# New PE/ACT schedule: batches of eight units, a PSUM bank for transposes and MLP, a single Z bank, paced gathers

A Trainium2 kernel in raw Bass, reviewed for correctness before it was run.

## The reference

~~~python
import numpy as np
import jax
import jax.numpy as jnp
def _softmax(x, axis=-1):
    return jax.nn.softmax(x, axis=axis)
def _gelu(x):
    return jax.nn.gelu(x, approximate=True)
def _silu(x):
    return jax.nn.silu(x)
def _sigmoid(x):
    return jax.nn.sigmoid(x)
def _layernorm(x, axis=-1, eps=1e-05):
    m = jnp.mean(x, axis=axis, keepdims=True)
    v = jnp.var(x, axis=axis, keepdims=True)
    return (x - m) / jnp.sqrt(v + eps)
def _scatter_add(tgt, idx, src, axis=0):
    return tgt.at[idx].add(src)
def _segment_sum(src, seg, n):
    return jax.ops.segment_sum(src, seg, n)
kernel_name = 'mk_dlrm_tower_d1_rec_r8_325c94'
def setup_inputs(seed: int=0):
    np.random.seed(seed)
    _w = jnp.asarray
    def _rec_inputs():
        import jax
        import jax.numpy as jnp
        _tk = jax.random.key(seed)
        dense_ctx = jax.random.normal(jax.random.fold_in(_tk, 190), (2048, 16), jnp.float32)
        ids = jnp.stack([jax.random.randint(jax.random.fold_in(_tk, 200 + f), (2048,), 0, v, jnp.int32) for f, v in enumerate([12500, 1250, 1250, 125000, 1250, 12500, 125000, 1000, 1000, 125000, 12500, 1250, 12500, 1250, 1000, 1250, 1250, 1250, 1250, 1250, 1000, 1000, 1250, 1000, 1250, 12500, 12500, 1250, 1250, 12500, 1250, 1000, 1000, 1000, 1000, 1250, 1250, 1000, 1000, 1250])], axis=1)
        tbl_0 = 0.05 * jax.random.normal(jax.random.fold_in(_tk, 500 + 0), (12500, 64), jnp.float32)
        tbl_1 = 0.05 * jax.random.normal(jax.random.fold_in(_tk, 500 + 1), (1250, 64), jnp.float32)
        tbl_2 = 0.05 * jax.random.normal(jax.random.fold_in(_tk, 500 + 2), (1250, 64), jnp.float32)
        tbl_3 = 0.05 * jax.random.normal(jax.random.fold_in(_tk, 500 + 3), (125000, 64), jnp.float32)
        tbl_4 = 0.05 * jax.random.normal(jax.random.fold_in(_tk, 500 + 4), (1250, 64), jnp.float32)
        tbl_5 = 0.05 * jax.random.normal(jax.random.fold_in(_tk, 500 + 5), (12500, 64), jnp.float32)
        tbl_6 = 0.05 * jax.random.normal(jax.random.fold_in(_tk, 500 + 6), (125000, 64), jnp.float32)
        tbl_7 = 0.05 * jax.random.normal(jax.random.fold_in(_tk, 500 + 7), (1000, 64), jnp.float32)
        tbl_8 = 0.05 * jax.random.normal(jax.random.fold_in(_tk, 500 + 8), (1000, 64), jnp.float32)
        tbl_9 = 0.05 * jax.random.normal(jax.random.fold_in(_tk, 500 + 9), (125000, 64), jnp.float32)
        tbl_10 = 0.05 * jax.random.normal(jax.random.fold_in(_tk, 500 + 10), (12500, 64), jnp.float32)
        tbl_11 = 0.05 * jax.random.normal(jax.random.fold_in(_tk, 500 + 11), (1250, 64), jnp.float32)
        tbl_12 = 0.05 * jax.random.normal(jax.random.fold_in(_tk, 500 + 12), (12500, 64), jnp.float32)
        tbl_13 = 0.05 * jax.random.normal(jax.random.fold_in(_tk, 500 + 13), (1250, 64), jnp.float32)
        tbl_14 = 0.05 * jax.random.normal(jax.random.fold_in(_tk, 500 + 14), (1000, 64), jnp.float32)
        tbl_15 = 0.05 * jax.random.normal(jax.random.fold_in(_tk, 500 + 15), (1250, 64), jnp.float32)
        tbl_16 = 0.05 * jax.random.normal(jax.random.fold_in(_tk, 500 + 16), (1250, 64), jnp.float32)
        tbl_17 = 0.05 * jax.random.normal(jax.random.fold_in(_tk, 500 + 17), (1250, 64), jnp.float32)
        tbl_18 = 0.05 * jax.random.normal(jax.random.fold_in(_tk, 500 + 18), (1250, 64), jnp.float32)
        tbl_19 = 0.05 * jax.random.normal(jax.random.fold_in(_tk, 500 + 19), (1250, 64), jnp.float32)
        tbl_20 = 0.05 * jax.random.normal(jax.random.fold_in(_tk, 500 + 20), (1000, 64), jnp.float32)
        tbl_21 = 0.05 * jax.random.normal(jax.random.fold_in(_tk, 500 + 21), (1000, 64), jnp.float32)
        tbl_22 = 0.05 * jax.random.normal(jax.random.fold_in(_tk, 500 + 22), (1250, 64), jnp.float32)
        tbl_23 = 0.05 * jax.random.normal(jax.random.fold_in(_tk, 500 + 23), (1000, 64), jnp.float32)
        tbl_24 = 0.05 * jax.random.normal(jax.random.fold_in(_tk, 500 + 24), (1250, 64), jnp.float32)
        tbl_25 = 0.05 * jax.random.normal(jax.random.fold_in(_tk, 500 + 25), (12500, 64), jnp.float32)
        tbl_26 = 0.05 * jax.random.normal(jax.random.fold_in(_tk, 500 + 26), (12500, 64), jnp.float32)
        tbl_27 = 0.05 * jax.random.normal(jax.random.fold_in(_tk, 500 + 27), (1250, 64), jnp.float32)
        tbl_28 = 0.05 * jax.random.normal(jax.random.fold_in(_tk, 500 + 28), (1250, 64), jnp.float32)
        tbl_29 = 0.05 * jax.random.normal(jax.random.fold_in(_tk, 500 + 29), (12500, 64), jnp.float32)
        tbl_30 = 0.05 * jax.random.normal(jax.random.fold_in(_tk, 500 + 30), (1250, 64), jnp.float32)
        tbl_31 = 0.05 * jax.random.normal(jax.random.fold_in(_tk, 500 + 31), (1000, 64), jnp.float32)
        tbl_32 = 0.05 * jax.random.normal(jax.random.fold_in(_tk, 500 + 32), (1000, 64), jnp.float32)
        tbl_33 = 0.05 * jax.random.normal(jax.random.fold_in(_tk, 500 + 33), (1000, 64), jnp.float32)
        tbl_34 = 0.05 * jax.random.normal(jax.random.fold_in(_tk, 500 + 34), (1000, 64), jnp.float32)
        tbl_35 = 0.05 * jax.random.normal(jax.random.fold_in(_tk, 500 + 35), (1250, 64), jnp.float32)
        tbl_36 = 0.05 * jax.random.normal(jax.random.fold_in(_tk, 500 + 36), (1250, 64), jnp.float32)
        tbl_37 = 0.05 * jax.random.normal(jax.random.fold_in(_tk, 500 + 37), (1000, 64), jnp.float32)
        tbl_38 = 0.05 * jax.random.normal(jax.random.fold_in(_tk, 500 + 38), (1000, 64), jnp.float32)
        tbl_39 = 0.05 * jax.random.normal(jax.random.fold_in(_tk, 500 + 39), (1250, 64), jnp.float32)
        _rk = jax.random.fold_in(_tk, 7)
        W_top1 = 0.0354441 * jax.random.normal(jax.random.fold_in(_tk, 801), (796, 512), jnp.float32)
        W_top2 = 0.0441942 * jax.random.normal(jax.random.fold_in(_tk, 802), (512, 256), jnp.float32)
        W_top3 = 0.0625 * jax.random.normal(jax.random.fold_in(_tk, 803), (256, 1), jnp.float32)
        b_top1 = jnp.zeros((512,), jnp.float32)
        b_top2 = jnp.zeros((256,), jnp.float32)
        return (dense_ctx, ids, tbl_0, tbl_1, tbl_2, tbl_3, tbl_4, tbl_5, tbl_6, tbl_7, tbl_8, tbl_9, tbl_10, tbl_11, tbl_12, tbl_13, tbl_14, tbl_15, tbl_16, tbl_17, tbl_18, tbl_19, tbl_20, tbl_21, tbl_22, tbl_23, tbl_24, tbl_25, tbl_26, tbl_27, tbl_28, tbl_29, tbl_30, tbl_31, tbl_32, tbl_33, tbl_34, tbl_35, tbl_36, tbl_37, tbl_38, tbl_39, W_top1, b_top1, W_top2, b_top2, W_top3)
    dense_ctx, ids, tbl_0, tbl_1, tbl_2, tbl_3, tbl_4, tbl_5, tbl_6, tbl_7, tbl_8, tbl_9, tbl_10, tbl_11, tbl_12, tbl_13, tbl_14, tbl_15, tbl_16, tbl_17, tbl_18, tbl_19, tbl_20, tbl_21, tbl_22, tbl_23, tbl_24, tbl_25, tbl_26, tbl_27, tbl_28, tbl_29, tbl_30, tbl_31, tbl_32, tbl_33, tbl_34, tbl_35, tbl_36, tbl_37, tbl_38, tbl_39, W_top1, b_top1, W_top2, b_top2, W_top3 = _rec_inputs()
    def _L0_rec_setup():
        import jax, jax.numpy as jnp
        import numpy as np
        def _pair_indices(num_fields):
            i_idx, j_idx = np.triu_indices(num_fields, k=1)
            return (jnp.asarray(i_idx), jnp.asarray(j_idx))
        key = jax.random.key(seed)
        k1, k2 = jax.random.split(key)
        B, F, D = (256, 40, 64)
        P = F * (F - 1) // 2
        x = jax.random.normal(k1, (B, F, D), dtype=jnp.float32)
        W = jax.random.normal(k2, (P, D, D), dtype=jnp.float32) * (1.0 / np.sqrt(D))
        return {'x': x, 'W': W}
    _L0_rec_all = _L0_rec_setup()
    _L0_rec_in = {k: v for k, v in _L0_rec_all.items() if k in ('W',)}
    del _L0_rec_all
    return {'dense_ctx': dense_ctx, 'ids': ids, 'tbl_0': tbl_0, 'tbl_1': tbl_1, 'tbl_2': tbl_2, 'tbl_3': tbl_3, 'tbl_4': tbl_4, 'tbl_5': tbl_5, 'tbl_6': tbl_6, 'tbl_7': tbl_7, 'tbl_8': tbl_8, 'tbl_9': tbl_9, 'tbl_10': tbl_10, 'tbl_11': tbl_11, 'tbl_12': tbl_12, 'tbl_13': tbl_13, 'tbl_14': tbl_14, 'tbl_15': tbl_15, 'tbl_16': tbl_16, 'tbl_17': tbl_17, 'tbl_18': tbl_18, 'tbl_19': tbl_19, 'tbl_20': tbl_20, 'tbl_21': tbl_21, 'tbl_22': tbl_22, 'tbl_23': tbl_23, 'tbl_24': tbl_24, 'tbl_25': tbl_25, 'tbl_26': tbl_26, 'tbl_27': tbl_27, 'tbl_28': tbl_28, 'tbl_29': tbl_29, 'tbl_30': tbl_30, 'tbl_31': tbl_31, 'tbl_32': tbl_32, 'tbl_33': tbl_33, 'tbl_34': tbl_34, 'tbl_35': tbl_35, 'tbl_36': tbl_36, 'tbl_37': tbl_37, 'tbl_38': tbl_38, 'tbl_39': tbl_39, 'W_top1': W_top1, 'b_top1': b_top1, 'W_top2': W_top2, 'b_top2': b_top2, 'W_top3': W_top3, 'L0_rec_W': _L0_rec_in['W']}
def reference(dense_ctx, ids, tbl_0, tbl_1, tbl_2, tbl_3, tbl_4, tbl_5, tbl_6, tbl_7, tbl_8, tbl_9, tbl_10, tbl_11, tbl_12, tbl_13, tbl_14, tbl_15, tbl_16, tbl_17, tbl_18, tbl_19, tbl_20, tbl_21, tbl_22, tbl_23, tbl_24, tbl_25, tbl_26, tbl_27, tbl_28, tbl_29, tbl_30, tbl_31, tbl_32, tbl_33, tbl_34, tbl_35, tbl_36, tbl_37, tbl_38, tbl_39, W_top1, b_top1, W_top2, b_top2, W_top3, L0_rec_W):
    import jax
    import jax.numpy as jnp
    def _L0_rec_ref(x, W):
        import jax, jax.numpy as jnp
        import numpy as np
        def _pair_indices(num_fields):
            i_idx, j_idx = np.triu_indices(num_fields, k=1)
            return (jnp.asarray(i_idx), jnp.asarray(j_idx))
        B, F, D = x.shape
        i_idx, j_idx = _pair_indices(F)
        vi = x[:, i_idx, :]
        vj = x[:, j_idx, :]
        viW = jnp.einsum('bpd,pde->bpe', vi, W)
        out = jnp.einsum('bpe,bpe->bp', viW, vj)
        return out
    e = jnp.stack([tbl_0[ids[:, 0]], tbl_1[ids[:, 1]], tbl_2[ids[:, 2]], tbl_3[ids[:, 3]], tbl_4[ids[:, 4]], tbl_5[ids[:, 5]], tbl_6[ids[:, 6]], tbl_7[ids[:, 7]], tbl_8[ids[:, 8]], tbl_9[ids[:, 9]], tbl_10[ids[:, 10]], tbl_11[ids[:, 11]], tbl_12[ids[:, 12]], tbl_13[ids[:, 13]], tbl_14[ids[:, 14]], tbl_15[ids[:, 15]], tbl_16[ids[:, 16]], tbl_17[ids[:, 17]], tbl_18[ids[:, 18]], tbl_19[ids[:, 19]], tbl_20[ids[:, 20]], tbl_21[ids[:, 21]], tbl_22[ids[:, 22]], tbl_23[ids[:, 23]], tbl_24[ids[:, 24]], tbl_25[ids[:, 25]], tbl_26[ids[:, 26]], tbl_27[ids[:, 27]], tbl_28[ids[:, 28]], tbl_29[ids[:, 29]], tbl_30[ids[:, 30]], tbl_31[ids[:, 31]], tbl_32[ids[:, 32]], tbl_33[ids[:, 33]], tbl_34[ids[:, 34]], tbl_35[ids[:, 35]], tbl_36[ids[:, 36]], tbl_37[ids[:, 37]], tbl_38[ids[:, 38]], tbl_39[ids[:, 39]]], axis=1)
    z = _L0_rec_ref(e, L0_rec_W)
    z = z.reshape(z.shape[0], -1)
    h = jnp.concatenate([z, dense_ctx], axis=1)
    h = jnp.maximum(h @ W_top1 + b_top1, 0.0)
    h = jnp.maximum(h @ W_top2 + b_top2, 0.0)
    y = h @ W_top3
    return y
_drawn_inputs = setup_inputs
def setup_inputs(seed=0):
    import zlib
    import numpy as np
    out = dict(_drawn_inputs(seed))
    spreads = {'b_top1': (0.0, 0.1), 'b_top2': (0.0, 0.1)}
    factors = {}
    for name, (base, spread) in spreads.items():
        noise = np.random.default_rng([zlib.crc32(name.encode()), seed]).standard_normal(out[name].shape)
        drawn = base * np.exp(spread * noise) if base else spread * noise
        out[name] = jnp.asarray(drawn.astype(out[name].dtype))
    for name, factor in factors.items():
        out[name] = (out[name] * factor).astype(out[name].dtype)
    return out
~~~

## The kernel before

This version passed the check below.

~~~python
import concourse.bass as bass
import concourse.mybir as mybir
import numpy as np
from contextlib import ExitStack
B, F, D, DENSE = 2048, 40, 64, 16
N1, N2 = 512, 256
P128 = 128
GROUPS = 4
GB = B // GROUPS
TILES = GB // P128
PAIRS = F // 2
def unit_list():
    out = []
    for k in reversed(range(PAIRS)):
        out += [(k, jp) for jp in range(PAIRS - 1, k, -1)]
        if k % 2 == 0:
            out.append((k, k))
    return out
UNITS = unit_list()
NU = len(UNITS)
QUADS = NU // 2
ZT = 7
FIRST_QUADS = QUADS - 16 * (ZT - 1)
DENSE_ROW = 16
W_COLS = 2 * D
W_UNITS, W_SLOTS = 10, 3
W_LOADS = NU // W_UNITS
START = {}
for _n, (_k, _jp) in enumerate(UNITS):
    START.setdefault(_k, _n)
START[PAIRS - 1] = 0
def z_tile(q):
    return (0, q) if q < FIRST_QUADS else (1 + (q - FIRST_QUADS) // 16, (q - FIRST_QUADS) % 16)
def tile_end(t):
    return FIRST_QUADS + 16 * t
def z_place(block, half):
    tile, at = z_tile(block // 4)
    return 32 * (block % 4) + 2 * at + half, tile
def unit_pairs(n):
    k, jp = UNITS[n]
    if k == jp:
        return [(0, 1, 2 * k, 2 * k + 1, False), (1, 0, 2 * k + 2, 2 * k + 3, True)]
    return [(b, h, 2 * k + b, 2 * jp + h, False) for b in range(2) for h in range(2)]
def z_slot(g, t):
    return ZT if t == 0 and g % 2 else t
U_SLOTS, P_SLOTS, STAGE_SLOTS = 3, 12, 6
BATCH = 4
PACE = 6.4
MLP_STEPS = N1 // P128 + N2 // P128 + 1
TOTAL = GROUPS * NU
def tr_at(m):
    g, r = divmod(m, PAIRS)
    if g == 0:
        first = START[PAIRS - 1 - r]
        return first - 0.5 + 0.01 * r if r < 9 else min(first - 4.5, PACE * m - 16)
    return max(PACE * m - 14, (g - 1) * NU + 8) + 0.01 * r + 0.3
def red_at(q):
    batch = 2 * q // BATCH
    return min((batch + 2) * BATCH - 0.5 + 0.0001 * (q % BATCH), TOTAL - 0.4 + 0.0001 * q)
def mlp_at(g, m):
    at = red_at((g + 1) * QUADS - 1)
    if g == GROUPS - 1:
        return at + 0.01 * (m + 1)
    return at + (m + 1) * BATCH + 0.1 + (BATCH if m >= 4 else 0) + (BATCH if m == 6 else 0)
def pe_order():
    steps = [(tr_at(m), ("tr", *divmod(m, PAIRS))) for m in range(GROUPS * PAIRS)]
    steps += [(n, ("main", *divmod(n, NU))) for n in range(TOTAL)]
    steps += [(red_at(q), ("red", *divmod(q, QUADS))) for q in range(GROUPS * QUADS)]
    steps += [(mlp_at(g, m), ("mlp", g, m)) for g in range(GROUPS) for m in range(MLP_STEPS)]
    return [s for _, s in sorted(steps, key=lambda x: x[0])]
PE_STEPS = pe_order()
U_USES = [s for s in PE_STEPS if s[0] != "red"]
U_AT = {s: k for k, s in enumerate(U_USES)}
def act_order():
    steps = [(tr_at(m) + 0.001, ("v", *divmod(m, PAIRS))) for m in range(GROUPS * PAIRS)]
    steps += [(red_at(g * QUADS + tile_end(t) - 1) + 0.001, ("z", g, t)) for g in range(GROUPS) for t in range(ZT)]
    steps += [(mlp_at(g, m) + 0.001, ("mlp", g, m)) for g in range(GROUPS) for m in range(MLP_STEPS)]
    return [s for _, s in sorted(steps, key=lambda x: x[0])]
def build(nc, ids, tables, dense_t, w_units, w1, b1, w2, b2, w3, y):
    fp32, i32 = mybir.dt.float32, mybir.dt.int32
    ALU = mybir.AluOpType
    ACT = mybir.ActivationFunctionType
    ctx = ExitStack()
    with ctx:
        def sb(name, shape, dt=fp32):
            return ctx.enter_context(nc.sbuf_tensor(name, shape, dt))
        def sem(name):
            return ctx.enter_context(nc.semaphore(name))
        V = sb("V", [P128, 2, PAIRS, GB])
        wf = sb("wf", [P128, W_SLOTS, W_UNITS * W_COLS])
        P = sb("P", [P128, P_SLOTS, 2, GB])
        z = sb("z", [P128, ZT + 1, GB])
        w1s = sb("w1s", [P128, ZT, N1])
        w2s = sb("w2s", [P128, N1 // P128, N2])
        w3s = sb("w3s", [P128, N2 // P128])
        b1s = sb("b1s", [P128, N1 // P128])
        b2s = sb("b2s", [P128, N2 // P128])
        h1 = sb("h1", [P128, N1 // P128, GB])
        h2 = sb("h2", [P128, N2 // P128, GB])
        ys = sb("ys", [P128, GB])
        stage = sb("stage", [P128, STAGE_SLOTS, TILES, P128])
        idx = sb("idx", [P128, GROUPS * TILES, F], i32)
        ident = sb("ident", [P128, P128])
        sel = sb("sel", [P128, 62])
        Ups = ctx.enter_context(nc.psum_tensor("Ups", [P128, U_SLOTS, 2, GB], fp32))
        Zps = ctx.enter_context(nc.psum_tensor("Zps", [P128, 2, GB], fp32))
        idx_loaded = sem("idx_loaded")
        consts_loaded = sem("consts_loaded")
        ident_zeroed = sem("ident_zeroed")
        ident_ready = sem("ident_ready")
        sel_zeroed = sem("sel_zeroed")
        sel_ready = sem("sel_ready")
        gathered = [sem(f"gathered{n}") for n in range(STAGE_SLOTS)]
        wf_loaded = [sem(f"wf_loaded{n}") for n in range(W_SLOTS)]
        dense_loaded = sem("dense_loaded")
        tr_done = sem("tr_done")
        main_done = sem("main_done")
        red_done = sem("red_done")
        mlp_done = sem("mlp_done")
        mul_done = sem("mul_done")
        v_done = sem("v_done")
        z_done = sem("z_done")
        mlp_out = sem("mlp_out")
        y_written = sem("y_written")
        block = ctx.enter_context(nc.Block())
        def wait(eng, s, value):
            if value > 0:
                eng.wait_ge(s, value)
        @block.sync
        def _(sp):
            sp.dma_start(idx[:, :, :], ids).then_inc(idx_loaded, 16)
            for c in range(GROUPS * W_LOADS):
                if c == W_SLOTS:
                    for dst, src in (
                        (w1s[:, :, :], w1),
                        (w2s[:, :, :], w2.rearrange("(k p) n -> p k n", p=P128)),
                        (w3s[:, :], w3),
                        (b1s[:, :], b1),
                        (b2s[:, :], b2),
                    ):
                        sp.dma_start(dst, src).then_inc(consts_loaded, 16)
                wait(sp, main_done, (c - W_SLOTS + 1) * W_UNITS)
                x = c % W_LOADS
                sp.dma_start(wf[:, c % W_SLOTS, :], w_units[:, x * W_UNITS * W_COLS:(x + 1) * W_UNITS * W_COLS]
                             ).then_inc(wf_loaded[c % W_SLOTS], 16)
            sp.wait_ge(y_written, 16 * GROUPS)
        @block.gpsimd
        def _(pool):
            pool.memset(ident[:, :], 0.0).then_inc(ident_zeroed, 1)
            pool.wait_ge(ident_zeroed, 1)
            pool.affine_select(out=ident[:, :], in_=ident[:, :], compare_op=ALU.not_equal, fill=1.0, base=0,
                               pattern=[[-1, P128]], channel_multiplier=1).then_inc(ident_ready, 1)
            pool.wait_ge(idx_loaded, 16)
            for m in range(GROUPS * PAIRS):
                g, r = divmod(m, PAIRS)
                wait(pool, tr_done, m - STAGE_SLOTS + 1)
                for t in range(TILES):
                    for f in range(2):
                        field = 2 * (PAIRS - 1 - r) + f
                        pool.indirect_dma_start(
                            out=stage[:, m % STAGE_SLOTS, t, D * f:D * f + D], out_offset=None, in_=tables[field][:, :],
                            in_offset=bass.IndirectOffsetOnAxis(ap=idx[:, g * TILES + t, field:field + 1], axis=0),
                        ).then_inc(gathered[m % STAGE_SLOTS], 16)
        @block.scalar
        def _(act):
            for kind, g, x in act_order():
                if kind == "v":
                    m = g * PAIRS + x
                    slot = U_AT[("tr", g, x)] % U_SLOTS
                    act.wait_ge(tr_done, m + 1)
                    wait(act, mul_done, (g - 1) * NU)
                    act.copy(V[:, g % 2, PAIRS - 1 - x, :], Ups[:, slot, 0, :]).then_inc(v_done, 1)
                elif kind == "z":
                    act.wait_ge(red_done, g * QUADS + tile_end(x))
                    if g and x:
                        act.wait_ge(mlp_done, (g - 1) * MLP_STEPS + 4)
                    if g > 1 and not x:
                        act.wait_ge(mlp_done, (g - 2) * MLP_STEPS + 4)
                    act.copy(z[:, z_slot(g, x), :], Zps[:, (g * ZT + x) % 2, :]).then_inc(z_done, 1)
                    if x == 0:
                        act.wait_ge(z_done, g * ZT + 1)
                        act.dma_start(z[DENSE_ROW:DENSE_ROW + DENSE, z_slot(g, 0), :],
                                      dense_t[:, g * GB:(g + 1) * GB]).then_inc(dense_loaded, 16)
                else:
                    slot = U_AT[("mlp", g, x)] % U_SLOTS
                    if g == 0 and x == 0:
                        act.wait_ge(consts_loaded, 16 * 5)
                    act.wait_ge(mlp_done, g * MLP_STEPS + x + 1)
                    if x < 4:
                        act.activation(h1[:, x, :], Ups[:, slot, 0, :], ACT.Relu, bias=b1s[:, x:x + 1]
                                       ).then_inc(mlp_out, 1)
                    elif x < 6:
                        act.activation(h2[:, x - 4, :], Ups[:, slot, 0, :], ACT.Relu, bias=b2s[:, x - 4:x - 3]
                                       ).then_inc(mlp_out, 1)
                    else:
                        wait(act, y_written, 16 * g)
                        act.copy(ys[0:1, :], Ups[0:1, slot, 0, :]).then_inc(mlp_out, 1)
                        act.wait_ge(mlp_out, (g + 1) * MLP_STEPS)
                        act.dma_start(y[g * GB:(g + 1) * GB, :].rearrange("n o -> o n"), ys[0:1, :]
                                      ).then_inc(y_written, 16)
        @block.vector
        def _(dve):
            dve.memset(sel[:, :], 0.0).then_inc(sel_zeroed, 1)
            dve.wait_ge(sel_zeroed, 1)
            dve.memset(sel[0:D, 30:31], 1.0).then_inc(sel_ready, 1)
            dve.memset(sel[D:P128, 31:32], 1.0).then_inc(sel_ready, 1)
            for n in range(TOTAL):
                g, x = divmod(n, NU)
                k, jp = UNITS[x]
                slot = U_AT[("main", g, x)] % U_SLOTS
                if k == jp:
                    v = V[:, g % 2, k:k + 2, :]
                else:
                    v = V[:, g % 2, jp:jp + 1, :].to_broadcast([P128, 2, GB])
                dve.wait_ge(main_done, n + 1)
                wait(dve, red_done, (n - P_SLOTS) // 2 + 1)
                dve.tensor_tensor(P[:, n % P_SLOTS, :, :], Ups[:, slot, :, :], v, ALU.mult).then_inc(mul_done, 1)
        @block.tensor
        def _(pe):
            pe.wait_ge(ident_ready, 1)
            pe.wait_ge(sel_ready, 2)
            def wait_slot(step):
                k = U_AT[step] - U_SLOTS
                if k < 0:
                    return
                kind, g, x = U_USES[k]
                if kind == "main":
                    pe.wait_ge(mul_done, g * NU + x + 1)
                elif kind == "tr":
                    pe.wait_ge(v_done, g * PAIRS + x + 1)
                else:
                    pe.wait_ge(mlp_out, g * MLP_STEPS + x + 1)
            for step in PE_STEPS:
                kind, g, x = step
                if kind != "red":
                    wait_slot(step)
                    slot = U_AT[step] % U_SLOTS
                if kind == "tr":
                    m = g * PAIRS + x
                    pe.wait_ge(gathered[m % STAGE_SLOTS], 16 * 2 * TILES * (m // STAGE_SLOTS + 1))
                    for t in range(TILES):
                        last = pe.transpose(Ups[:, slot, 0, P128 * t:P128 * (t + 1)], stage[:, m % STAGE_SLOTS, t, :],
                                            ident[:, :])
                    last.then_inc(tr_done, 1)
                elif kind == "main":
                    n = g * NU + x
                    k, jp = UNITS[x]
                    c, u = divmod(n, W_UNITS)
                    if u == 0:
                        pe.wait_ge(wf_loaded[c % W_SLOTS], 16 * (c // W_SLOTS + 1))
                    pe.wait_ge(v_done, g * PAIRS + PAIRS - k)
                    for b in range(2):
                        rows = slice(D * b, D * b + D)
                        pair = k + 1 if b and k == jp else k
                        last = pe.matmul(Ups[:, slot, b, :], wf[rows, c % W_SLOTS, u * W_COLS:(u + 1) * W_COLS],
                                         V[rows, g % 2, pair, :], start=True, stop=True)
                    last.then_inc(main_done, 1)
                elif kind == "red":
                    tile, q = z_tile(x)
                    pe.wait_ge(mul_done, g * NU + 2 * x + 2)
                    if q == 0:
                        wait(pe, z_done, g * ZT + tile - 1)
                    for strip in range(4):
                        n = g * NU + 2 * x + strip // 2
                        last = pe.matmul(Zps[32 * strip:32 * strip + 32, (g * ZT + tile) % 2, :],
                                         sel[:, 30 - 2 * q:62 - 2 * q], P[:, n % P_SLOTS, strip % 2, :],
                                         start=q == 0, stop=x + 1 == tile_end(tile))
                    last.then_inc(red_done, 1)
                elif x < 4:
                    if x == 0:
                        pe.wait_ge(consts_loaded, 16 * 5)
                        pe.wait_ge(dense_loaded, 16 * (g + 1))
                    for k in range(ZT):
                        if x == 0 and k in (0, ZT - 1):
                            pe.wait_ge(z_done, g * ZT + (ZT if k else ZT - 1))
                        last = pe.matmul(Ups[:, slot, 0, :], w1s[:, k, P128 * x:P128 * (x + 1)], z[:, z_slot(g, k), :],
                                         start=k == 0, stop=k == ZT - 1)
                    last.then_inc(mlp_done, 1)
                elif x < 6:
                    for k in range(4):
                        if x == 4:
                            pe.wait_ge(mlp_out, g * MLP_STEPS + k + 1)
                        last = pe.matmul(Ups[:, slot, 0, :], w2s[:, k, P128 * (x - 4):P128 * (x - 3)], h1[:, k, :],
                                         start=k == 0, stop=k == 3)
                    last.then_inc(mlp_done, 1)
                else:
                    for k in range(2):
                        pe.wait_ge(mlp_out, g * MLP_STEPS + 5 + k)
                        last = pe.matmul(Ups[0:1, slot, 0, :], w3s[:, k:k + 1], h2[:, k, :], start=k == 0, stop=k == 1)
                    last.then_inc(mlp_done, 1)
def kernel(**inputs):
    import concourse.bacc as bacc
    from concourse.bass_utils import run_bass_kernel_spmd
    W = np.asarray(inputs["L0_rec_W"])
    W1 = np.asarray(inputs["W_top1"])
    first = {}
    for i in range(F):
        first[i] = sum(F - 1 - a for a in range(i))
    wu = np.zeros((2, D, NU, 2, D), W.dtype)
    w1 = np.zeros((P128, ZT, N1), W1.dtype)
    for n in range(NU):
        for block, half, i, j, turned in unit_pairs(n):
            pair = first[i] + j - i - 1
            wu[block, :, n, half, :] = W[pair].T if turned else W[pair]
            row, tile = z_place(2 * n + block, half)
            w1[row, tile] = W1[pair]
    pairs = F * (F - 1) // 2
    w1[DENSE_ROW:DENSE_ROW + DENSE, 0] = W1[pairs:]
    arrays = {
        "ids": np.ascontiguousarray(np.asarray(inputs["ids"]).reshape(B // P128, P128, F).transpose(1, 0, 2)),
        "dense_t": np.ascontiguousarray(np.asarray(inputs["dense_ctx"]).T),
        "w_units": wu.reshape(P128, NU * W_COLS),
        "w1": w1,
        "b1": np.ascontiguousarray(np.asarray(inputs["b_top1"]).reshape(-1, P128).T),
        "w2": np.ascontiguousarray(inputs["W_top2"]),
        "b2": np.ascontiguousarray(np.asarray(inputs["b_top2"]).reshape(-1, P128).T),
        "w3": np.ascontiguousarray(np.asarray(inputs["W_top3"]).reshape(-1, P128).T),
    }
    for f in range(F):
        arrays[f"tbl_{f}"] = np.ascontiguousarray(inputs[f"tbl_{f}"])
    nc = bacc.Bacc("TRN2", target_bir_lowering=False, num_devices=1)
    t = {k: nc.dram_tensor(k, a.shape, mybir.dt.from_np(a.dtype), kind="ExternalInput").ap()
         for k, a in arrays.items()}
    y = nc.dram_tensor("y", [B, 1], mybir.dt.float32, kind="ExternalOutput").ap()
    build(nc, t["ids"], [t[f"tbl_{f}"] for f in range(F)], t["dense_t"], t["w_units"], t["w1"], t["b1"],
          t["w2"], t["b2"], t["w3"], y)
    r = run_bass_kernel_spmd(nc, [arrays], core_ids=[0])
    return r.results[0]["y"]
~~~

## The change

The change gives the main products all three double-bank `Ups` slots and moves the transposes and MLP outputs to their own bank, `Tps`. `Zps` shrinks to one bank to pay for it. Transposes, reductions and MLP steps are grouped at boundaries of eight units so that the main matmuls run in longer uninterrupted stretches. The gathers of later groups are spread out against `mul_done`, which lets `stage` drop to five slots. The last group's MLP uses the idle `Ups` banks so that its layers need not take turns on one bank.

~~~diff
--- before.py
+++ after.py
@@ -42,40 +42,43 @@
         return [(0, 1, 2 * k, 2 * k + 1, False), (1, 0, 2 * k + 2, 2 * k + 3, True)]
     return [(b, h, 2 * k + b, 2 * jp + h, False) for b in range(2) for h in range(2)]
 def z_slot(g, t):
     return ZT if t == 0 and g % 2 else t
-U_SLOTS, P_SLOTS, STAGE_SLOTS = 3, 12, 6
-BATCH = 4
-PACE = 6.4
+U_SLOTS, P_SLOTS, STAGE_SLOTS = 3, 12, 5
+BATCH, LAG = 8, 4
 MLP_STEPS = N1 // P128 + N2 // P128 + 1
 TOTAL = GROUPS * NU
+RAMP_UNITS, UNITS_PER_PAIR, PAIR_LEAD = 112, 10, 18
+def boundary(n):
+    return n + (BATCH - 1 - n) % BATCH + 0.5
 def tr_at(m):
-    g, r = divmod(m, PAIRS)
-    if g == 0:
-        first = START[PAIRS - 1 - r]
-        return first - 0.5 + 0.01 * r if r < 9 else min(first - 4.5, PACE * m - 16)
-    return max(PACE * m - 14, (g - 1) * NU + 8) + 0.01 * r + 0.3
+    if m < PAIRS:
+        first = START[PAIRS - 1 - m]
+        return first - 0.5 + 0.01 * m if m < 9 else min(first - 4.5, 6.4 * m - 16)
+    return boundary(RAMP_UNITS + UNITS_PER_PAIR * (m - PAIRS) + PAIR_LEAD) + 0.0001 * (m % PAIRS)
+def gather_after(m, i):
+    if m < PAIRS:
+        return 0
+    return RAMP_UNITS + UNITS_PER_PAIR * (m - PAIRS) + i * UNITS_PER_PAIR // (2 * TILES)
 def red_at(q):
-    batch = 2 * q // BATCH
-    return min((batch + 2) * BATCH - 0.5 + 0.0001 * (q % BATCH), TOTAL - 0.4 + 0.0001 * q)
+    last = 2 * q + 1
+    return min(boundary(last + LAG), TOTAL - 0.4) + 0.01 + 0.00001 * q
 def mlp_at(g, m):
     at = red_at((g + 1) * QUADS - 1)
-    if g == GROUPS - 1:
-        return at + 0.01 * (m + 1)
-    return at + (m + 1) * BATCH + 0.1 + (BATCH if m >= 4 else 0) + (BATCH if m == 6 else 0)
+    return at + 0.01 * (m + 1) if g == GROUPS - 1 else int(at) + (m + 1 + (m >= 4) + (m == 6)) * BATCH + 0.6
 def pe_order():
     steps = [(tr_at(m), ("tr", *divmod(m, PAIRS))) for m in range(GROUPS * PAIRS)]
     steps += [(n, ("main", *divmod(n, NU))) for n in range(TOTAL)]
     steps += [(red_at(q), ("red", *divmod(q, QUADS))) for q in range(GROUPS * QUADS)]
     steps += [(mlp_at(g, m), ("mlp", g, m)) for g in range(GROUPS) for m in range(MLP_STEPS)]
     return [s for _, s in sorted(steps, key=lambda x: x[0])]
 PE_STEPS = pe_order()
-U_USES = [s for s in PE_STEPS if s[0] != "red"]
-U_AT = {s: k for k, s in enumerate(U_USES)}
+T_USES = [s for s in PE_STEPS if s[0] in ("tr", "mlp") and s[:2] != ("mlp", GROUPS - 1)]
+T_AT = {s: k for k, s in enumerate(T_USES)}
 def act_order():
-    steps = [(tr_at(m) + 0.001, ("v", *divmod(m, PAIRS))) for m in range(GROUPS * PAIRS)]
-    steps += [(red_at(g * QUADS + tile_end(t) - 1) + 0.001, ("z", g, t)) for g in range(GROUPS) for t in range(ZT)]
-    steps += [(mlp_at(g, m) + 0.001, ("mlp", g, m)) for g in range(GROUPS) for m in range(MLP_STEPS)]
+    steps = [(tr_at(m) + 0.000001, ("v", *divmod(m, PAIRS))) for m in range(GROUPS * PAIRS)]
+    steps += [(red_at(g * QUADS + tile_end(t) - 1) + 0.000001, ("z", g, t)) for g in range(GROUPS) for t in range(ZT)]
+    steps += [(mlp_at(g, m) + 0.000001, ("mlp", g, m)) for g in range(GROUPS) for m in range(MLP_STEPS)]
     return [s for _, s in sorted(steps, key=lambda x: x[0])]
 def build(nc, ids, tables, dense_t, w_units, w1, b1, w2, b2, w3, y):
     fp32, i32 = mybir.dt.float32, mybir.dt.int32
     ALU = mybir.AluOpType
@@ -102,9 +105,10 @@
         idx = sb("idx", [P128, GROUPS * TILES, F], i32)
         ident = sb("ident", [P128, P128])
         sel = sb("sel", [P128, 62])
         Ups = ctx.enter_context(nc.psum_tensor("Ups", [P128, U_SLOTS, 2, GB], fp32))
-        Zps = ctx.enter_context(nc.psum_tensor("Zps", [P128, 2, GB], fp32))
+        Tps = ctx.enter_context(nc.psum_tensor("Tps", [P128, GB], fp32))
+        Zps = ctx.enter_context(nc.psum_tensor("Zps", [P128, GB], fp32))
         idx_loaded = sem("idx_loaded")
         consts_loaded = sem("consts_loaded")
         ident_zeroed = sem("ident_zeroed")
         ident_ready = sem("ident_ready")
@@ -122,8 +126,10 @@
         z_done = sem("z_done")
         mlp_out = sem("mlp_out")
         y_written = sem("y_written")
         block = ctx.enter_context(nc.Block())
+        def mlp_bank(g, x):
+            return Ups[:, x // 2, x % 2, :] if g == GROUPS - 1 and x < 6 else Tps[:, :]
         def wait(eng, s, value):
             if value > 0:
                 eng.wait_ge(s, value)
         @block.sync
@@ -155,8 +161,9 @@
                 g, r = divmod(m, PAIRS)
                 wait(pool, tr_done, m - STAGE_SLOTS + 1)
                 for t in range(TILES):
                     for f in range(2):
+                        wait(pool, mul_done, gather_after(m, 2 * t + f))
                         field = 2 * (PAIRS - 1 - r) + f
                         pool.indirect_dma_start(
                             out=stage[:, m % STAGE_SLOTS, t, D * f:D * f + D], out_offset=None, in_=tables[field][:, :],
                             in_offset=bass.IndirectOffsetOnAxis(ap=idx[:, g * TILES + t, field:field + 1], axis=0),
@@ -165,37 +172,36 @@
         def _(act):
             for kind, g, x in act_order():
                 if kind == "v":
                     m = g * PAIRS + x
-                    slot = U_AT[("tr", g, x)] % U_SLOTS
                     act.wait_ge(tr_done, m + 1)
                     wait(act, mul_done, (g - 1) * NU)
-                    act.copy(V[:, g % 2, PAIRS - 1 - x, :], Ups[:, slot, 0, :]).then_inc(v_done, 1)
+                    act.copy(V[:, g % 2, PAIRS - 1 - x, :], Tps[:, :]).then_inc(v_done, 1)
                 elif kind == "z":
                     act.wait_ge(red_done, g * QUADS + tile_end(x))
                     if g and x:
                         act.wait_ge(mlp_done, (g - 1) * MLP_STEPS + 4)
                     if g > 1 and not x:
                         act.wait_ge(mlp_done, (g - 2) * MLP_STEPS + 4)
-                    act.copy(z[:, z_slot(g, x), :], Zps[:, (g * ZT + x) % 2, :]).then_inc(z_done, 1)
+                    act.copy(z[:, z_slot(g, x), :], Zps[:, :]).then_inc(z_done, 1)
                     if x == 0:
                         act.wait_ge(z_done, g * ZT + 1)
                         act.dma_start(z[DENSE_ROW:DENSE_ROW + DENSE, z_slot(g, 0), :],
                                       dense_t[:, g * GB:(g + 1) * GB]).then_inc(dense_loaded, 16)
                 else:
-                    slot = U_AT[("mlp", g, x)] % U_SLOTS
+                    out = mlp_bank(g, x)
                     if g == 0 and x == 0:
                         act.wait_ge(consts_loaded, 16 * 5)
                     act.wait_ge(mlp_done, g * MLP_STEPS + x + 1)
                     if x < 4:
-                        act.activation(h1[:, x, :], Ups[:, slot, 0, :], ACT.Relu, bias=b1s[:, x:x + 1]
+                        act.activation(h1[:, x, :], out, ACT.Relu, bias=b1s[:, x:x + 1]
                                        ).then_inc(mlp_out, 1)
                     elif x < 6:
-                        act.activation(h2[:, x - 4, :], Ups[:, slot, 0, :], ACT.Relu, bias=b2s[:, x - 4:x - 3]
+                        act.activation(h2[:, x - 4, :], out, ACT.Relu, bias=b2s[:, x - 4:x - 3]
                                        ).then_inc(mlp_out, 1)
                     else:
                         wait(act, y_written, 16 * g)
-                        act.copy(ys[0:1, :], Ups[0:1, slot, 0, :]).then_inc(mlp_out, 1)
+                        act.copy(ys[0:1, :], out[0:1, :]).then_inc(mlp_out, 1)
                         act.wait_ge(mlp_out, (g + 1) * MLP_STEPS)
                         act.dma_start(y[g * GB:(g + 1) * GB, :].rearrange("n o -> o n"), ys[0:1, :]
                                       ).then_inc(y_written, 16)
         @block.vector
@@ -206,9 +212,9 @@
             dve.memset(sel[D:P128, 31:32], 1.0).then_inc(sel_ready, 1)
             for n in range(TOTAL):
                 g, x = divmod(n, NU)
                 k, jp = UNITS[x]
-                slot = U_AT[("main", g, x)] % U_SLOTS
+                slot = n % U_SLOTS
                 if k == jp:
                     v = V[:, g % 2, k:k + 2, :]
                 else:
                     v = V[:, g % 2, jp:jp + 1, :].to_broadcast([P128, 2, GB])
@@ -218,76 +224,74 @@
         @block.tensor
         def _(pe):
             pe.wait_ge(ident_ready, 1)
             pe.wait_ge(sel_ready, 2)
-            def wait_slot(step):
-                k = U_AT[step] - U_SLOTS
-                if k < 0:
+            def wait_bank(step):
+                if T_AT[step] == 0:
                     return
-                kind, g, x = U_USES[k]
-                if kind == "main":
-                    pe.wait_ge(mul_done, g * NU + x + 1)
-                elif kind == "tr":
+                kind, g, x = T_USES[T_AT[step] - 1]
+                if kind == "tr":
                     pe.wait_ge(v_done, g * PAIRS + x + 1)
                 else:
                     pe.wait_ge(mlp_out, g * MLP_STEPS + x + 1)
             for step in PE_STEPS:
                 kind, g, x = step
-                if kind != "red":
-                    wait_slot(step)
-                    slot = U_AT[step] % U_SLOTS
+                if step in T_AT:
+                    wait_bank(step)
                 if kind == "tr":
                     m = g * PAIRS + x
                     pe.wait_ge(gathered[m % STAGE_SLOTS], 16 * 2 * TILES * (m // STAGE_SLOTS + 1))
                     for t in range(TILES):
-                        last = pe.transpose(Ups[:, slot, 0, P128 * t:P128 * (t + 1)], stage[:, m % STAGE_SLOTS, t, :],
+                        last = pe.transpose(Tps[:, P128 * t:P128 * (t + 1)], stage[:, m % STAGE_SLOTS, t, :],
                                             ident[:, :])
                     last.then_inc(tr_done, 1)
                 elif kind == "main":
                     n = g * NU + x
                     k, jp = UNITS[x]
                     c, u = divmod(n, W_UNITS)
+                    wait(pe, mul_done, n - U_SLOTS + 1)
                     if u == 0:
                         pe.wait_ge(wf_loaded[c % W_SLOTS], 16 * (c // W_SLOTS + 1))
                     pe.wait_ge(v_done, g * PAIRS + PAIRS - k)
                     for b in range(2):
                         rows = slice(D * b, D * b + D)
                         pair = k + 1 if b and k == jp else k
-                        last = pe.matmul(Ups[:, slot, b, :], wf[rows, c % W_SLOTS, u * W_COLS:(u + 1) * W_COLS],
+                        last = pe.matmul(Ups[:, n % U_SLOTS, b, :], wf[rows, c % W_SLOTS, u * W_COLS:(u + 1) * W_COLS],
                                          V[rows, g % 2, pair, :], start=True, stop=True)
                     last.then_inc(main_done, 1)
                 elif kind == "red":
                     tile, q = z_tile(x)
                     pe.wait_ge(mul_done, g * NU + 2 * x + 2)
                     if q == 0:
-                        wait(pe, z_done, g * ZT + tile - 1)
+                        wait(pe, z_done, g * ZT + tile)
                     for strip in range(4):
                         n = g * NU + 2 * x + strip // 2
-                        last = pe.matmul(Zps[32 * strip:32 * strip + 32, (g * ZT + tile) % 2, :],
+                        last = pe.matmul(Zps[32 * strip:32 * strip + 32, :],
                                          sel[:, 30 - 2 * q:62 - 2 * q], P[:, n % P_SLOTS, strip % 2, :],
                                          start=q == 0, stop=x + 1 == tile_end(tile))
                     last.then_inc(red_done, 1)
                 elif x < 4:
+                    out = mlp_bank(g, x)
                     if x == 0:
                         pe.wait_ge(consts_loaded, 16 * 5)
                         pe.wait_ge(dense_loaded, 16 * (g + 1))
                     for k in range(ZT):
                         if x == 0 and k in (0, ZT - 1):
                             pe.wait_ge(z_done, g * ZT + (ZT if k else ZT - 1))
-                        last = pe.matmul(Ups[:, slot, 0, :], w1s[:, k, P128 * x:P128 * (x + 1)], z[:, z_slot(g, k), :],
+                        last = pe.matmul(out, w1s[:, k, P128 * x:P128 * (x + 1)], z[:, z_slot(g, k), :],
                                          start=k == 0, stop=k == ZT - 1)
                     last.then_inc(mlp_done, 1)
                 elif x < 6:
                     for k in range(4):
                         if x == 4:
                             pe.wait_ge(mlp_out, g * MLP_STEPS + k + 1)
-                        last = pe.matmul(Ups[:, slot, 0, :], w2s[:, k, P128 * (x - 4):P128 * (x - 3)], h1[:, k, :],
+                        last = pe.matmul(mlp_bank(g, x), w2s[:, k, P128 * (x - 4):P128 * (x - 3)], h1[:, k, :],
                                          start=k == 0, stop=k == 3)
                     last.then_inc(mlp_done, 1)
                 else:
                     for k in range(2):
                         pe.wait_ge(mlp_out, g * MLP_STEPS + 5 + k)
-                        last = pe.matmul(Ups[0:1, slot, 0, :], w3s[:, k:k + 1], h2[:, k, :], start=k == 0, stop=k == 1)
+                        last = pe.matmul(mlp_bank(g, x)[0:1, :], w3s[:, k:k + 1], h2[:, k, :], start=k == 0, stop=k == 1)
                     last.then_inc(mlp_done, 1)
 def kernel(**inputs):
     import concourse.bacc as bacc
     from concourse.bass_utils import run_bass_kernel_spmd
~~~

## The check

The check is the build for the chip, then a run in the instruction-level simulator with its race detector on. The run must end, and the outputs must be finite and agree with the reference within bounds. The ways it can end:

A. it passes
B. a data race: two accesses to the same memory (SBUF, PSUM or DRAM) that nothing orders, a PSUM bank conflict among them
C. a semaphore race: a wait that different increments can meet, or an increment or clear that is not ordered with a wait and can change what the wait sees
D. deadlock or hang: instructions wait on each other for ever, whether the build finds the cycle, the simulator stops, or the run times out
E. NaN or inf turns up in an output or on the way
F. wrong values: finite, but they differ from the reference by more than the check allows
G. a read of memory that was never written or still holds another tile's data, or an access out of bounds
H. the build refuses the kernel: no space, an operand or instruction that the hardware rules do not allow, or a check of the builder such as low-precision accumulation
I. the chip stops the program with an error

## The review, before the run

Constants: NU=200, QUADS=100, TOTAL=800, and tile ends fall at quads 4, 20, …, 100. PSUM is 6 + 1 + 1 = 8 banks, so it fits.

**Ups.** Main n waits `mul_done` ≥ n-2, which covers the multiply of unit n-3, the slot's last reader. The last group's MLP has no bank wait, but the last `red` has already waited for `mul_done` ≥ 800. Its six outputs use six distinct banks. Safe.

**Tps.** `wait_bank` waits for the ACT read of the preceding use, and ACT and PE order these uses alike. `mlp(3,6)` is outside `T_AT`, but the mains with k=0 in group 3 have waited `v_done` ≥ 80, so transpose 79 has been copied out. Safe.

**Zps.** The first quad of a tile waits `z_done` ≥ g*ZT+tile, so every earlier tile has been copied. Each `start` clears only its own quadrant of the bank. Batches straddle tile ends (quads 2–5 at 15.5), yet the z copy sorts between quads 3 and 4 on ACT, so there is no cycle.

**P.** Multiply n needs quad (n-12)//2. Main n needs multiply n-3, hence quad (n-15)//2, which is placed no later than n-2.49. No deadlock.

**V.** Transposes of later groups fall at boundary(130+10j) and always precede their first use (r=10: 231.5 against 250). Overwriting waits `mul_done` ≥ (g-1)*200.

**stage and gathers.** Gather m waits `tr_done` ≥ m-4, correct for five slots. Its largest `mul_done` wait is 120+10j, while the PE has passed main 130+10j before that transpose. `gathered[slot]` counts 128 per use, and its next increments start only after the transpose that waited for them.

**z, h1, h2, ys.** z(g,1) falls at 200g+47.51, after mlp(g-1,3) at 200g+39.6, so `mlp_done` ≥ (g-1)*7+4 can be met. The h1, h2 and ys reuse waits still hold.

**dense_loaded.** This is the place that deserves the least trust. One semaphore serves four DMAs, one per group. ACT issues each right after z(g,0), and only the PE waits on it, with `pe.wait_ge(dense_loaded, 16 * (g + 1))` in mlp(g,0). ACT never waits for one dense load before issuing the next.

- Old schedule: mlp(0,0) stood at 203.5+4+0.1 = 207.6 and z(1,0) at about 211.5. ACT's own mlp(0,0) step waited for `mlp_done` ≥ 1, so the second dense load was issued only after the PE had passed its wait for 16.
- New schedule: red 99 is at boundary(203) = 207.5, so mlp(0,0) is at 207+8+0.6 = 215.6. Red 103 is at boundary(211) = 215.5, so z(1,0) is at about 215.511. ACT now issues the second dense load before its mlp(0,0) step.
- The PE also passes red 104, which waits for `z_done` ≥ 8, before it reaches the dense wait. The second load can therefore already be in flight when the PE waits for 16.
- 200 is a multiple of 8, so the inversion repeats for the waits of 32 and 48.

Nothing orders the first DMA's increments before the second's. The Trainium skill's "DMA: Bandwidth & Descriptors" says DMAs of one issuing engine need not complete in order, and that two in flight on one semaphore can jointly meet a wait meant for the first. A wait for 16 can thus be met by load 1, or by a mix, while the PE reads rows 16–31 of slot 0 written by load 0. In simulated time load 0 finished long before, so the values would be right, but a detector that looks at ordering has a case. The other DMA semaphores avoid this: per-slot semaphores, a wait for the full total, or a wait between successive loads.

Numerics, weight layout and dtypes are unchanged. Slicing `out[0:1, :]` from an AP matches existing use.

A 21%, B 9%, C 62%, D 3%, E 1%, F 1%, G 1%, H 1%, I 1%.

Forecast: C.

## The result

The version failed with a semaphore race.

~~~text
SemaphoreRace: PE (I-7048) waits for semaphore $114 dense_loaded >= 16, which can be met by Activation (I-2716) (incremented it to 16) and also by Activation (I-2778) (incremented it to 32): on hardware the wait may pass after either.
~~~

## The repair

A later version passed the same check. Against the failing version:

~~~diff
--- before.py
+++ after.py
@@ -64,7 +64,7 @@
     return min(boundary(last + LAG), TOTAL - 0.4) + 0.01 + 0.00001 * q
 def mlp_at(g, m):
     at = red_at((g + 1) * QUADS - 1)
-    return at + 0.01 * (m + 1) if g == GROUPS - 1 else int(at) + (m + 1 + (m >= 4) + (m == 6)) * BATCH + 0.6
+    return at + 0.01 * (m + 1) if g == GROUPS - 1 else int(at) + (m + (m >= 4) + (m == 6)) * BATCH + 0.6
 def pe_order():
     steps = [(tr_at(m), ("tr", *divmod(m, PAIRS))) for m in range(GROUPS * PAIRS)]
     steps += [(n, ("main", *divmod(n, NU))) for n in range(TOTAL)]
~~~

## Why

**The fault.** One semaphore, `dense_loaded`, counts four loads, one per group. ACT issues each load straight after its copy z(g,0) with `.then_inc(dense_loaded, 16)`. Only the PE waits on it, in mlp(g,0), with `pe.wait_ge(dense_loaded, 16 * (g + 1))`. The wait for 16 belongs to load 0 alone if load 1 cannot be issued until the PE has passed that wait. No line states this; it must follow from the order of ACT's steps.

**The arithmetic.** `boundary` lands on n ≡ 7 mod 8, plus 0.5.

- Quad 99 ends in unit 199. 199 + 4 = 203 rounds to 207.5, so `red_at(99)` is about 207.511.
- The changed `mlp_at` puts mlp(0,0) at 207 + 8 + 0.6 = 215.6.
- z(1,0) follows quad 103, whose last unit is 207. 207 + 4 = 211 rounds to 215.5, so z(1,0) is at about 215.511.

ACT therefore runs z(1,0) and issues load 1 before its own mlp(0,0) step, the step that waits `act.wait_ge(mlp_done, g * MLP_STEPS + x + 1)`. For g = 1, x = 0 neither `mlp_done` wait in the z branch applies.

The PE has the same order. Quads 102 to 105 all sit at 215.51 and a little, ahead of mlp(0,0). Quad 104 opens tile 1 of group 1 and waits `z_done` ≥ 8, which z(1,0) supplies. When the PE then waits for 16, load 1 may be issued, in flight or finished, and nothing orders its increments against the wait. The message says this: the wait can be met by the increment to 16 and by the increment to 32.

Because 200 is a multiple of 8, groups 1 and 2 have the same inversion: mlp at 415.6 and 615.6, the next z at about 415.512 and 615.513.

In the passing version mlp(0,0) stood at about 207.6 and z(1,0) at about 211.5, so the order was the safe one.

**The repair.** Its single changed line replaces `m + 1` by `m`, moving all MLP steps of groups 0 to 2 one batch of eight earlier. mlp(0,0) is now at 207.6, ahead of z(1,0) at 215.511. On ACT, the mlp(0,0) step waits `mlp_done` ≥ 1. The PE raises `mlp_done` to 1 only after it has passed the dense wait for 16, so load 1 is issued after that wait. The same holds at 407.6 and 607.6 for the waits of 32 and 48. The last group has no later load.

This is a cure, because it restores a real chain of waits. The chain still hangs on where two steps sort: no wait written at a load holds it back until the PE has passed the preceding dense wait, so another change of `BATCH` could break it again. Only the move of m = 0 bears on this race; moving the other six steps keeps their spacing. A semaphore per group would need no order between the loads, and an ACT wait for `mlp_done` ≥ (g-1) * MLP_STEPS + 1 before the load for g > 0 would state the order; neither was run.

**Not settled.** The message does not say whether load 1 had landed when the PE waited in the simulation, nor whether the outputs would have been right.

## On a chip

The Trainium skill's "DMA: Bandwidth & Descriptors" reports that two DMAs in flight on one semaphore can jointly satisfy a wait meant for the first, so here the PE could read rows 16 to 31 of `z` before load 0 had fully landed and use the zeros the z copy left there, giving finite wrong values. By the code, load 0 is issued about 200 units before load 1, so real overlap looks unlikely; that no such harm occurs is not shown.

## The review in hindsight

The review named the cause and the right letter. The deciding step was to compute both schedule positions instead of trusting that a group's MLP comes before the next group's first z copy: "mlp(0,0) is at 207+8+0.6 = 215.6", against z(1,0) "at about 215.511". It did the same sum for the old schedule and found the opposite order, which showed that the old safety came from ACT's own `mlp_done` wait. It then checked the PE side through quad 104, and saw that 200 being a multiple of 8 repeats the inversion.

One claim went further than the evidence: "In simulated time load 0 finished long before, so the values would be right". That is plausible from the spacing of the two loads, but neither a line of code nor the tool message establishes it.

## What to carry to other kernels

When a schedule is re-timed, list every semaphore that counts several DMAs. For each wait, find the chain that keeps the next DMA from being issued before the wait has passed. If that chain is only the sort order of two steps on one engine, recompute both positions with the new constants. A wait that was safe under the old timing can become one that either of two loads can meet, though no line naming the semaphore has changed.
